# A change to a kernel

A Trainium2 kernel in raw Bass. Each change is traced through the code before it is run; then its result is given, and at the end why.

## The inputs

From the reference program:

~~~python
kernel_name = 'mk_seq_postln_d1_jaxref_r4_62a1d0'
~~~

The reference program's inputs, by name, type and shape:

~~~text
L0_attn_x: float32 [8, 512, 512]
L0_attn_in_proj_w: float32 [1536, 512]
L0_attn_in_proj_b: float32 [1536]
L0_attn_short_w: float32 [1536, 1, 3]
L0_attn_short_b: float32 [1536]
L0_attn_mlp_w0: float32 [64, 3]
L0_attn_mlp_b0: float32 [64]
L0_attn_sin_freq: float32 [1, 64]
L0_attn_mlp_w1: float32 [64, 64]
L0_attn_mlp_b1: float32 [64]
L0_attn_mlp_w2: float32 [64, 64]
L0_attn_mlp_b2: float32 [64]
L0_attn_mlp_w3: float32 [512, 64]
L0_attn_filter_bias: float32 [512]
L0_attn_out_proj_w: float32 [512, 512]
L0_attn_out_proj_b: float32 [512]
L0_ffn_wq_gate: int32 [1408, 512]
L0_ffn_s_gate: float32 [1408]
L0_ffn_wq_up: int32 [1408, 512]
L0_ffn_s_up: float32 [1408]
L0_ffn_wq_down: int32 [512, 1408]
L0_ffn_s_down: float32 [512]
~~~

## The kernel

This version passes the check below. Parts that the changes do not touch are left out, as marked.

~~~python
from contextlib import ExitStack
import concourse.bass as bass
from concourse import mybir
P = 128
NSEQ, L, D = 8, 512, 512
HID = 1408
TB = L // P
CB = D // P
HB = HID // P
TAPS = 3
ORDER = 64
HALVES = 2 * NSEQ
W = 2 * P
EPS = 1e-5
ZERO_POINT = 128.0
V, X1, X0 = 0, 1, 2
COLS = {V: 2, X1: 1, X0: 0}
MAGIC = 12582912.0
TWO_PI = 6.283185307179586
TWO_PI_HI = 6.28125
PI_BELOW = 3.1415925
LN1, LN2 = 0, 1
F32 = mybir.dt.float32
F32R = mybir.dt.float32r
F16 = mybir.dt.float16
BF16 = mybir.dt.bfloat16
I32 = mybir.dt.int32
ALU = mybir.AluOpType
ACT = mybir.ActivationFunctionType
NFLOAT, NGATE, NCODE = 18, 24, 35
def unit(n, beat):
    m, q = (n - 4, HB - 2 + beat) if beat < 2 else (n - 3, beat - 2)
    return (m, q) if 0 <= m < HALVES else None
def before(m, q):
    return (m, q - 1) if q else (m - 1, HB - 1)
PAIRS_OF_BEAT = [[(0, 0)], [(0, 1), (0, 2)], [(0, 3)], [(1, 1)], [(1, 2)], [(1, 3)], [(2, 2)], [(2, 3)], [(3, 3)], [], []]
PROJECTION_OF_BEAT = {1: (0, V), 2: (0, X1), 3: (1, V), 4: (1, X1), 5: (0, X0), 6: (1, X0)}
INVERSE_OF_BEAT = {2: 0, 5: 1, 8: 2}
SPECTRUM_OF_BEAT = {0: (0, 1), 3: (2,), 6: (3,)}
def shared(n, beat):
    ips, out, steps = n < HALVES, 0 <= n - 2 < HALVES, []
    if beat == 0 and 0 <= n - 3 < HALVES:
        steps += [("x2t", n - 3, 0), ("x2t", n - 3, 1)]
    if beat in (6, 7) and out:
        steps += [("op", n - 2, beat - 6)]
    if beat in PROJECTION_OF_BEAT and ips:
        steps += [("ip", n, *PROJECTION_OF_BEAT[beat])]
    if beat in (7, 8) and ips:
        steps += [("tv", n, beat - 7)]
    if beat == 1 and out:
        steps += [("iv", n - 2, 3)]
    if beat in INVERSE_OF_BEAT and 1 <= n <= HALVES:
        steps += [("iv", n - 1, INVERSE_OF_BEAT[beat])]
    if beat in (9, 10) and n > 0 and n % 2 == 1 and n + 1 < HALVES:
        steps += [("xt", (n + 1) // 2, 2 * (beat - 9) + b) for b in range(2)]
    return steps
READER = {"ip": "conv", "iv": "z", "op": "ln1", "tv": "vsplit", "xt": "xsplit", "x2t": "x2split"}
def readers(products):
    steps = []
    for kind, *at in products:
        steps += [(READER[kind], *at)]
        if kind == "ip" and at[2] == X1:
            steps += [("v1", at[0], at[1])]
    return steps
def beat_steps(n, beat):
    convs, out, ffn = 1 <= n <= HALVES, 0 <= n - 2 < HALVES, 0 <= n - 3 < HALVES
    done = 0 <= n - 4 < HALVES
    u = unit(n, beat)
    steps = []
    if u:
        steps += [("gu", *u)]
    earlier = shared(n, beat - 1) if beat else shared(n - 1, HB - 1)
    steps += readers([p for p in earlier if p[0] != "x2t"]) + shared(n, beat)
    if beat in SPECTRUM_OF_BEAT and convs:
        steps += [("fw", n - 1, j) for j in SPECTRUM_OF_BEAT[beat]]
    if beat == 0 and ffn:
        steps += readers(shared(n, beat))
    products = [(n - 1, j, i) for j, i in PAIRS_OF_BEAT[beat]] if convs else []
    if u:
# ... lines 80 to 96 left out
    elif beat == 2 and n - 4 == HALVES - 1:
        steps += [("dn", HALVES - 1, HB - 1)]
    if u:
        steps += [("wdload", *u)]
    if beat == 4 and done:
        steps += [("stat", LN2, n - 4, 0), ("stat", LN2, n - 4, 1), ("var", LN2, n - 4)]
    if beat == 5 and done:
        steps += [("norm", LN2, n - 4)]
        steps += [("store", n - 4, 0), ("store", n - 4, 1)]
    if beat == 5 and out:
        steps += [("resid", n - 2, 0), ("resid", n - 2, 1)]
    if beat in (7, 8) and out:
        steps += [("stat", LN1, n - 2, beat - 7)]
    if beat == 8 and out:
        steps += [("var", LN1, n - 2)]
    if beat == 9 and out:
        steps += [("norm", LN1, n - 2)]
    for i, ready in enumerate((1, 4, 7, 9)):
        if beat == ready and convs:
            steps += [("psplit", n - 1, i)]
    if beat == 10 and n % 2 == 1 and n + 3 < HALVES:
        steps += [("xload", (n + 3) // 2, tb) for tb in range(TB)]
    return steps
def setup_steps(n, beat):
    steps = []
    if n == 0:
        steps += [("stage", k) for k in {1: (2, 3), 2: (4, 5), 3: (6, 7), 4: (8,), 5: (9, 10), 6: (11, 12), 7: (13, 14),
                                         8: (15, 16), 9: (17,)}.get(beat, ())]
        steps += {1: [("net", 1)], 2: [("net", 2)], 3: [("kmm", d) for d in range(TB)],
                  5: [("spec", 0, 0), ("spec", 0, 1)], 6: [("spec", 1, 0), ("spec", 1, 1)],
                  7: [("spec", 2, 0), ("spec", 2, 1)], 9: [("spec", 3, 0), ("spec", 3, 1)]}.get(beat, [])
    if n in (1, 2):
        k = 2 * (11 * (n - 1) + beat - 2)
        steps += [("code", c) for c in (k, k + 1) if 0 <= c < NCODE]
    return steps
def program():
    steps = [("xt", 0, 0), ("xt", 0, 1), ("xsplit", 0, 0), ("xsplit", 0, 1), ("stage", 0), ("xt", 0, 2), ("xt", 0, 3),
             ("xsplit", 0, 2), ("xsplit", 0, 3), ("stage", 1), ("net", 0)]
    for n in range(HALVES + 4):
        for beat in range(HB):
            steps += beat_steps(n, beat) + setup_steps(n, beat)
    return steps
def count(steps, *kinds):
    return {s: k for k, s in enumerate(s for s in steps if s[0] in kinds)}
def build(nc, x, win, wout, wg, wu, wd, fwd, shifted, inv, decay, z_pos, w0, w1, w2, w3, net_cols, fbias,
          conv_w, conv_cols, gate_cols, up_cols, down_row, out_row, identity, out):
    ctx = ExitStack()
    with ctx:
        def sb(name, shape, dt):
            return ctx.enter_context(nc.sbuf_tensor(name, shape, dt))
        def sem(name):
            return ctx.enter_context(nc.semaphore(name))
        steps = program()
        use = count(steps, "xt", "ip", "tv", "iv", "op", "x2t")
# ... lines 151 to 160 left out
        ident = sb("ident", [P, P], F32)
        down_scale = sb("down_scale", [P, D], F32)
        out_bias = sb("out_bias", [P, D], F32)
        taps = sb("taps", [P, 12, TAPS], F32)
        in_out_bias = sb("in_out_bias", [P, 2, 12], F32)
        conv_bias = sb("conv_bias", [P, TAPS, 12], F32)
        gate_scale, up_scale = (sb(f"{n}_scale", [P, HB], F32) for n in ("gate", "up"))
        net = sb("net", [ORDER, 4], F32)
        small_w = sb("small_w", [ORDER, 3, ORDER], F32)
        minus_half = sb("minus_half", [P, 2], F32)
        xstage = sb("xstage", [P, TB, D], F32)
        xT_hi, xT_lo = (sb(f"xT_{n}", [P, CB, L], F32R) for n in ("hi", "lo"))
        cv = sb("cv", [P, 2, L], F32)
        cx1 = sb("cx1", [P, L], F32)
        cx0 = sb("cx0", [P, CB, L], F32)
        vT_hi, vT_lo = (sb(f"vT_{n}", [P, TB, W], F32R) for n in ("hi", "lo"))
        acc = sb("acc", [P, TB, 2, W], F32)
        acc_hi, acc_lo = (sb(f"acc_{n}", [P, 2, 2, W], F32R) for n in ("hi", "lo"))
        tmp = sb("tmp", [P, 4, 2, W], F32)
        za_hi, za_lo = (sb(f"za_{n}", [P, 2, L], F32R) for n in ("hi", "lo"))
        zb_hi, zb_lo = (sb(f"zb_{n}", [P, 2, 2, P], F32R) for n in ("hi", "lo"))
        x2 = sb("x2", [P, TB, D], F32)
        x2T_hi, x2T_lo = (sb(f"x2T_{n}", [P, CB, L], F16) for n in ("hi", "lo"))
        hid = sb("hid", [P, 2, W], F32)
        hid_hi, hid_lo = (sb(f"hid_{n}", [P, 2, W], F32R) for n in ("hi", "lo"))
        stats = sb("stats", [P, 2, 2, 6], F32)
        moments = sb("moments", [P, 2, 2, 2], F32)
        var_eps, rstd, shift = (sb(n, [P, 2, 2], F32) for n in ("var_eps", "rstd", "shift"))
        gate_up = [ctx.enter_context(nc.psum_tensor(f"gate_up{n}", [P, 2, W], F32)) for n in range(2)]
        down = [ctx.enter_context(nc.psum_tensor(f"down{n}", [P, D], F32)) for n in range(2)]
        spectrum = [ctx.enter_context(nc.psum_tensor(f"spectrum{n}", [P, 2, W], F32)) for n in range(2)]
        bank = [ctx.enter_context(nc.psum_tensor(f"bank{n}", [P, D], F32)) for n in range(2)]
        wd_scratch = nc.dram_tensor("wd_scratch", (HID, D), F32).ap()
        consts_in, taps_in, late_in, decay_in = sem("consts_in"), sem("taps_in"), sem("late_in"), sem("decay_in")
        staged = [sem(f"staged{n}") for n in range(4)]
        code_in = [sem(f"code_in{n}") for n in range(4)]
        wd_saved = [sem(f"wd_saved{n}") for n in range(4)]
        wd_in = [sem(f"wd_in{n}") for n in range(3)]
        x_in = [sem(f"x_in{n}") for n in range(TB)]
        res_in = [sem(f"res_in{n}") for n in range(TB)]
        stored = [sem(f"stored{n}") for n in range(TB)]
        stage_hi, stage_used, code_done = sem("stage_hi"), sem("stage_used"), sem("code_done")
        bias_step, half_set = sem("bias_step"), sem("half_set")
        net_mm, net_step, net_sin = sem("net_mm"), sem("net_step"), sem("net_sin")
        k_mm, k_done, filt_mm, filt_done = sem("k_mm"), sem("k_done"), sem("filt_mm"), sem("filt_done")
        bank_ready, spectrum_ready = sem("bank_ready"), sem("spectrum_ready")
        gate_up_ready, down_done = sem("gate_up_ready"), sem("down_done")
        bank_read, made_done = sem("bank_read"), sem("made_done")
        temp_added = sem("temp_added")
# ... lines 210 to 213 left out
        res_biased, x2_hi_done = sem("res_biased"), sem("x2_hi_done")
        silu_done, h_done, h_hi_done, h_lo_done = sem("silu_done"), sem("h_done"), sem("h_hi_done"), sem("h_lo_done")
        ln_stat, ln_mean, ln_var, ln_rstd, ln_shift, ln_done = (
            [sem(f"ln{w}_{n}") for w in (1, 2)] for n in ("stat", "mean", "var", "rstd", "shift", "done"))
        def f32(ap):
            return ap.bitcast(F32)
        def flat(ap):
            return ap.rearrange("p a b -> p (a b)")
        def rows(kb):
            return slice(kb * P, (kb + 1) * P)
        floats = []
# ... lines 225 to 235 left out
        def float_slot(k):
            src, hi, _ = floats[k]
            if len(src.shape) == 3:
                return x2[:, k % 4, :].rearrange("p (a c) -> p a c", a=2)
            return x2[:, k % 4, :src.shape[-1]]
        codes, down_code = [], {}
        for a in range(0, HID, D):
            b = min(a + D, HID)
            for src, dst in ((wg, wg_sb), (wu, wu_sb)):
                for kb in range(CB):
                    codes.append((src[rows(kb), a:b], b - a, dst[:, kb, a:b]))
            for j in range(a // P, b // P):
                down_code[j] = len(codes)
                codes.append((wd[rows(j), :], D, None))
        code_slots = [flat(x2T_lo[:, 0:2, :].bitcast(F32)), flat(x2T_lo[:, 2:4, :].bitcast(F32)), x2[:, 2, :], x2[:, 3, :]]
        saves_before = [[sum(codes[c][2] is None for c in range(n, k, 4)) for k in range(NCODE + 1)] for n in range(4)]
        assert len(floats) == NFLOAT and len(codes) == NCODE
        gate_codes = {0: down_code[0], 4: down_code[4], 8: down_code[8]}
        fwd_shifted = x2T_hi[:, :, :].bitcast(F32)
        filter_k = acc[:, :, :, :].rearrange("p d r c -> p d (r c)")
        arg = flat(tmp[:ORDER, 0, :, :]).rearrange("p (a b) -> p a b", a=4)
        turns = flat(tmp[:ORDER, 1, :, :]).rearrange("p (a b) -> p a b", a=4)
        def temp_of(step):
            return tmp[:, temp[step] % 4, :, :]
        def z_of(n, i):
            if n % 2 == 0:
                return za_hi[:, :, rows(i)], za_lo[:, :, rows(i)]
            return zb_hi[:, i % 2, :, :], zb_lo[:, i % 2, :, :]
        def pair_block(m, b):
            return 2 * (m % 2) + b
        block = ctx.enter_context(nc.Block())
        @block.sync
        def _(sp):
            def load_x(s, tb):
                if s:
                    sp.wait_ge(bank_ready, use["xt", s - 1, tb] + 1)
                row = (s * TB + tb) * P
                sp.dma_start(xstage[:, tb, :], x[row:row + P, :]).then_inc(x_in[tb], 16)
            def load_float(k):
                if k >= 4:
                    sp.wait_ge(stage_used, k - 3)
                sp.dma_start(float_slot(k), floats[k][0]).then_inc(staged[k % 4], 16)
            def load_code(k):
                src, cols, _ = codes[k]
                n = k % 4
                if k < 4 and n >= 2:
                    sp.wait_ge(stage_used, NFLOAT)
                elif k >= 4 and codes[k - 4][2] is None:
                    sp.wait_ge(wd_saved[n], 16 * saves_before[n][k])
                elif k >= 4:
                    sp.wait_ge(code_done, k - 3)
                sp.dma_start(code_slots[n][:, :cols].bitcast(I32), src).then_inc(code_in[n], 16)
            def load_down(index):
                j, n = index % HB, index % 3
                if index < HB:
                    sp.wait_ge(wd_saved[down_code[j] % 4], 16 * saves_before[down_code[j] % 4][down_code[j] + 1])
                if index >= 3:
                    sp.wait_ge(down_done, index - 2)
                sp.dma_start(f32(wd_sb[:, n, :]), wd_scratch[rows(j), :]).then_inc(wd_in[n], 16)
            load_x(0, 0)
            load_x(0, 1)
# ... lines 297 to 299 left out
            load_float(1)
            sp.dma_start(small_w[:, 1, :], w1).then_inc(consts_in, 16)
            sp.dma_start(small_w[:, 2, :], w2).then_inc(consts_in, 16)
            for k in range(2, 7):
                load_float(k)
            sp.dma_start(fwd_shifted[:, 0, :], fwd).then_inc(decay_in, 16)
            sp.dma_start(fwd_shifted[:, 1, :], shifted).then_inc(decay_in, 16)
            for k in range(7, NFLOAT):
                load_float(k)
            for tb in range(TB):
                load_x(1, tb)
            sp.wait_ge(k_mm, TB)
            sp.dma_start(down_scale[:, :], down_row).then_inc(late_in, 16)
            sp.dma_start(out_bias[:, :], out_row).then_inc(late_in, 16)
            for k in range(NCODE):
                load_code(k)
            for kind, *at in steps:
                if kind == "xload":
                    load_x(*at)
                elif kind == "wdload":
                    m, q = at
                    index = HB * m + q
                    for n in ((0, 1, 2) if index == 0 else (index + 2,)):
                        if n < HB * HALVES:
                            load_down(n)
                elif kind == "store":
                    m, b = at
                    tb = pair_block(m, b)
                    sp.wait_ge(ln_done[LN2], 2 * m + b + 1)
                    row = (m // 2 * TB + tb) * P
                    sp.dma_start(out[row:row + P, :], x2[:, tb, :]).then_inc(stored[tb], 16)
                elif kind == "resid":
                    m, b = at
                    tb = pair_block(m, b)
                    if m >= 2:
                        sp.wait_ge(stored[tb], 16 * (m // 2))
                    elif m == 1:
                        sp.wait_ge(code_done, NCODE)
                        sp.wait_ge(wd_saved[2], 16 * saves_before[2][NCODE])
                        sp.wait_ge(wd_saved[3], 16 * saves_before[3][NCODE])
                    row = (m // 2 * TB + tb) * P
                    sp.dma_start(x2[:, tb, :], x[row:row + P, :]).then_inc(res_in[tb], 16)
            for tb in range(TB):
                sp.wait_ge(stored[tb], 16 * NSEQ)
        @block.scalar
        def _(act):
            A = nc.scalar.activation
            act.dma_start(ident[:, :], identity).then_inc(taps_in, 16)
            act.dma_start(taps[:, :, :], conv_w).then_inc(taps_in, 16)
            act.dma_start(in_out_bias[:, :, :], conv_cols).then_inc(taps_in, 16)
# ... lines 350 to 353 left out
            act.dma_start(net[:, :], net_cols).then_inc(consts_in, 16)
            act.dma_start(out_bias[:ORDER, :], w3).then_inc(consts_in, 16)
            for d in range(TB):
                act.dma_start(filter_k[:, d, :], decay[rows(d), :]).then_inc(decay_in, 16)
            act.dma_start(flat(tmp[:1, 2, :, :]), fbias).then_inc(decay_in, 16)
            for kind, *at in steps:
                if kind == "stage":
# ... lines 361 to 367 left out
                elif kind == "spec":
                    d, r = at
                    act.wait_ge(filt_mm, 2 * d + r + 1)
                    A(filt[:, d, r, :], flat(spectrum[r][:, :, :]), ACT.Copy).then_inc(filt_done, 1)
                elif kind == "code":
                    k, = at
# ... lines 374 to 387 left out
                elif kind == "conv":
# ... lines 389 to 399 left out
                    for a, b in ((0, 1), (1, 2), (2, L)):
                        last = A(dst[:, a:b], bank[k % 2][:, a:b], ACT.Identity, scale=taps[:, q, 2:3],
                                 bias=conv_bias[:, min(a, 2), q:q + 1])
                    last.then_inc(tap2_done, 1)
                elif kind == "vsplit":
                    n, jp = at
                    k = use["tv", n, jp]
                    act.wait_ge(bank_ready, k + 1)
                    if n > 0:
                        act.wait_ge(spectrum_ready, TB * (n - 1) + 2 * jp + 2)
                    A(flat(vT_hi[:, 2 * jp:2 * jp + 2, :]), bank[k % 2][:, :], ACT.Copy).then_inc(v_hi_done, 1)
                elif kind == "psplit":
                    n, i = at
                    act.wait_ge(temp_added, temp["mul", n, i, i, 1] + 1)
                    if 4 * n + i >= 2:
                        act.wait_ge(bank_ready, use["iv", n - (i < 2), (i + 2) % 4] + 1)
                    A(acc_hi[:, i % 2, :, :], acc[:, i, :, :], ACT.Copy).then_inc(acc_hi_done, 1)
                elif kind == "z":
                    n, i = at
                    act.wait_ge(bank_read, use["iv", n, i] + 1)
                    s, h = n // 2, n % 2
                    if h == 0 and s > 0:
                        act.wait_ge(bank_ready, use["op", 2 * (s - 1) + i // 2, i % 2] + 1)
                    elif h == 1 and i >= 2:
                        act.wait_ge(bank_ready, use["op", 2 * s, i - 2] + 1)
                    elif h == 1 and s > 0:
                        act.wait_ge(bank_ready, use["op", 2 * s - 1, i] + 1)
                    A(z_of(n, i)[0], cx0[:, 2 * h:2 * h + 2, rows(i)], ACT.Copy).then_inc(z_hi_done, 1)
                elif kind == "norm":
                    w, m = at
                    act.wait_ge(ln_shift[w], m + 1)
                    for b in range(2):
                        tb = pair_block(m, b)
                        A(x2[:, tb, :], x2[:, tb, :], ACT.Identity, scale=rstd[:, w, b:b + 1],
                          bias=shift[:, w, b:b + 1]).then_inc(ln_done[w], 1)
                elif kind == "x2split":
                    m, b = at
                    k = use["x2t", m, b]
                    act.wait_ge(bank_ready, k + 1)
                    if m >= 2:
                        act.wait_ge(gate_up_ready, HB * (m - 1))
                    src = bank[k % 2][:, :].rearrange("p (c t) -> p c t", c=CB)
                    A(x2T_hi[:, :, rows(pair_block(m, b))], src, ACT.Copy).then_inc(x2_hi_done, 1)
                elif kind == "silu":
                    m, q = at
                    k = HB * m + q
                    act.wait_ge(gate_up_ready, k + 1)
                    if k >= 2:
                        act.wait_ge(h_lo_done, k - 1)
                    A(hid[:, k % 2, :], gate_up[k % 2][:, 0, :], ACT.Silu, scale=gate_scale[:, q:q + 1]).then_inc(silu_done, 1)
                elif kind == "hhi":
                    m, q = at
# ... lines 452 to 457 left out
        def _(pool):
            G = nc.gpsimd
            G.memset(minus_half[:, :], -0.5).then_inc(half_set, 1)
            for kind, *at in steps:
                if kind == "v1":
                    n, c = at
                    pool.wait_ge(bank_read, use["ip", n, c, X1] + 1)
                    G.tensor_tensor(cv[:, c, :], cv[:, c, :], cx1[:, :], ALU.mult).then_inc(v1_done, 1)
                elif kind == "acc":
                    n, j, i, part = at
                    first, second = ("mul", n, j, i, 0), ("mul", n, j, i, 1)
                    if part == 0 and j:
                        pool.wait_ge(made_done, made[first] + 1)
                        pool.wait_ge(temp_added, temp["mul", n, j - 1, i, 1] + 1)
                        G.tensor_tensor(acc[:, i, :, :], acc[:, i, :, :], temp_of(first), ALU.add).then_inc(temp_added, 1)
                    elif part:
                        pool.wait_ge(made_done, made[second] + 1)
                        if j:
                            pool.wait_ge(temp_added, temp[first] + 1)
                        t = temp_of(second)
                        G.tensor_tensor(acc[:, i, 0, :], acc[:, i, 0, :], t[:, 1, :], ALU.subtract)
                        G.tensor_tensor(acc[:, i, 1, :], acc[:, i, 1, :], t[:, 0, :], ALU.add).then_inc(temp_added, 1)
                elif kind == "psplit":
                    n, i = at
                    pool.wait_ge(acc_hi_done, TB * n + i + 1)
                    G.tensor_tensor(acc_lo[:, i % 2, :, :], acc[:, i, :, :], f32(acc_hi[:, i % 2, :, :]), ALU.subtract)\
                     .then_inc(acc_lo_done, 1)
                elif kind == "z":
                    n, i = at
                    h = n % 2
                    hi, lo = z_of(n, i)
                    pool.wait_ge(z_hi_done, TB * n + i + 1)
                    G.tensor_tensor(lo, cx0[:, 2 * h:2 * h + 2, rows(i)], f32(hi), ALU.subtract).then_inc(z_lo_done, 1)
                elif kind == "resid":
                    m, b = at
                    tb = pair_block(m, b)
                    pool.wait_ge(res_in[tb], 16 * (m // 2 + 1))
                    if m == 0:
                        pool.wait_ge(late_in, 32)
                    G.tensor_tensor(x2[:, tb, :], x2[:, tb, :], out_bias[:, :], ALU.add).then_inc(res_biased, 1)
                elif kind == "x2add":
                    m, b = at
                    tb = pair_block(m, b)
                    pool.wait_ge(made_done, made["ln2", m, b] + 1)
                    G.tensor_tensor(x2[:, tb, :], x2[:, tb, :], flat(temp_of(("ln2", m, b))), ALU.add).then_inc(temp_added, 1)
                elif kind == "var":
                    w, m = at
                    pool.wait_ge(ln_var[w], m + 1)
                    pool.wait_ge(ln_done[w], 2 * m)
                    G.tensor_tensor(rstd[:, w, :], var_eps[:, w, :], minus_half[:, :], ALU.pow).then_inc(ln_rstd[w], 1)
        @block.vector
        def _(dve):
            Vv = nc.vector
            TT, STT, TS = Vv.tensor_tensor, Vv.scalar_tensor_tensor, Vv.tensor_scalar
            dve.wait_ge(taps_in, 80)
            done = 0
            for row, tap, base in ((0, 2, in_out_bias[:, 1, :]), (1, 1, conv_bias[:, 0, :]), (2, 0, conv_bias[:, 1, :])):
                TT(conv_bias[:, row, :], in_out_bias[:, 0, :], taps[:, :, tap], ALU.mult).then_inc(bias_step, 1)
                dve.wait_ge(bias_step, done + 1)
                TT(conv_bias[:, row, :], conv_bias[:, row, :], base, ALU.add).then_inc(bias_step, 1)
                dve.wait_ge(bias_step, done + 2)
                done += 2
            for kind, *at in steps:
                if kind == "stage":
                    k, = at
                    dve.wait_ge(stage_hi, k + 1)
                    _, hi, lo = floats[k]
                    TT(lo, float_slot(k), f32(hi), ALU.subtract).then_inc(stage_used, 1)
                elif kind == "net":
                    layer, = at
# ... lines 528 to 577 left out
                elif kind == "mul":
# ... lines 579 to 588 left out
                    else:
                        if temp[step] >= 4:
                            dve.wait_ge(temp_added, temp[step] - 3)
                        dst = temp_of(step)
                    k_part = filt[:, i - j, part:part + 1, h * W:(h + 1) * W].to_broadcast([P, 2, W])
                    TT(dst, spectrum[j % 2][:, :, :], k_part, ALU.mult).then_inc(made_done, 1)
                elif kind == "z":
                    n, i = at
                    h = n % 2
                    k = use["iv", n, i]
                    dve.wait_ge(bank_ready, k + 1)
                    dve.wait_ge(bank_read, use["ip", n, 1, X0] + 1)
                    y = cx0[:, 2 * h:2 * h + 2, rows(i)]
                    TT(y, bank[k % 2][:, :W].rearrange("p (c t) -> p c t", c=2), y, ALU.mult).then_inc(bank_read, 1)
                elif kind == "ln1":
                    m, b = at
                    k = use["op", m, b]
                    tb = pair_block(m, b)
                    dve.wait_ge(bank_ready, k + 1)
                    dve.wait_ge(res_biased, 2 * m + b + 1)
                    TT(x2[:, tb, :], bank[k % 2][:, :], x2[:, tb, :], ALU.add).then_inc(bank_read, 1)
                elif kind == "ln2":
                    m, b = at
                    dve.wait_ge(down_done, HB * (m + 1))
                    if m == 0:
                        dve.wait_ge(late_in, 32)
                    step = ("ln2", m, b)
                    dve.wait_ge(temp_added, temp[step] - 3)
                    TT(flat(temp_of(step)), down[b][:, :], down_scale[:, :], ALU.mult).then_inc(made_done, 1)
                elif kind == "stat":
                    w, m, b = at
                    if w == LN1:
                        dve.wait_ge(bank_read, use["op", m, b] + 1)
                    else:
                        dve.wait_ge(temp_added, temp["ln2", m, b] + 1)
                    Vv.bn_stats(stats[:, w, b, :], x2[:, pair_block(m, b), :]).then_inc(ln_stat[w], 1)
                elif kind == "var":
                    w, m = at
                    for b in range(2):
                        dve.wait_ge(ln_stat[w], 2 * m + b + 1)
                        Vv.bn_aggr(moments[:, w, b, :], stats[:, w, b, :]).then_inc(ln_mean[w], 1)
                    dve.wait_ge(ln_mean[w], 2 * m + 2)
                    TS(var_eps[:, w, :], moments[:, w, :, 1], EPS, None, ALU.add).then_inc(ln_var[w], 1)
                elif kind == "norm":
                    w, m = at
# ... lines 634 to 636 left out
                elif kind == "x2split":
# ... lines 638 to 640 left out
                    if m == 0:
                        dve.wait_ge(code_done, NCODE)
                        dve.wait_ge(wd_saved[0], 16 * saves_before[0][NCODE])
                        dve.wait_ge(wd_saved[1], 16 * saves_before[1][NCODE])
                    src = bank[k % 2][:, :].rearrange("p (c t) -> p c t", c=CB)
                    ts = rows(pair_block(m, b))
                    TT(x2T_lo[:, :, ts], src, x2T_hi[:, :, ts], ALU.subtract).then_inc(bank_read, 1)
                elif kind == "hmul":
                    m, q = at
# ... lines 650 to 659 left out
        def _(pe):
            mm = nc.tensor.matmul
            def three(out_ap, terms):
                last, n = None, len(terms)
                for k, (ah, al, bh, bl) in enumerate(terms):
                    mm(out_ap, ah, bh, start=k == 0, stop=False)
                    mm(out_ap, ah, bl, start=False, stop=False)
                    last = mm(out_ap, al, bh, start=False, stop=k == n - 1)
                return last
            def free_bank(k):
                if k >= 2:
                    pe.wait_ge(bank_read, k - 1)
                return bank[k % 2]
            pe.wait_ge(taps_in, 80)
            for kind, *at in steps:
# ... lines 675 to 687 left out
                elif kind == "spec":
                    d, r = at
                    if d == 0:
                        pe.wait_ge(k_done, TB + 1)
                        pe.wait_ge(decay_in, 16 * (TB + 3))
                    else:
                        pe.wait_ge(filt_done, 2 * d + r - 1)
                    dst, cs = flat(spectrum[r][:, :, :]), rows(r)
                    last = mm(dst, fwd_shifted[:, 0, cs], filter_k[:, d, :], start=True, stop=d == 0)
                    if d:
                        last = mm(dst, fwd_shifted[:, 1, cs], filter_k[:, d - 1, :], start=False, stop=True)
                    last.then_inc(filt_mm, 1)
                elif kind == "ip":
                    n, c, t = at
                    k = use["ip", n, c, t]
                    dst = free_bank(k)
                    if n < 2:
                        pe.wait_ge(stage_used, (0, 7)[n] + 2 * t + 2)
                    if n % 2 == 0 and (c, t) == (0, V):
                        pe.wait_ge(bank_read, use["xt", n // 2, TB - 1] + 1)
                    at0 = COLS[t] * D + (2 * (n % 2) + c) * P
                    cs = slice(at0, at0 + P)
                    three(dst[:, :], [(win_hi[:, kb, cs], win_lo[:, kb, cs], xT_hi[:, kb, :], xT_lo[:, kb, :])
                                      for kb in range(CB)]).then_inc(bank_ready, 1)
                elif kind == "xt":
                    s, tb = at
                    k = use["xt", s, tb]
                    dst = free_bank(k)
                    pe.wait_ge(x_in[tb], 16 * (s + 1))
                    for c in range(CB):
                        last = nc.tensor.transpose(dst[:, rows(c)], xstage[:, tb, rows(c)], ident[:, :])
                    last.then_inc(bank_ready, 1)
                elif kind == "tv":
                    n, jp = at
                    k = use["tv", n, jp]
                    dst = free_bank(k)
                    pe.wait_ge(v1_done, 2 * n + 2)
                    for j in range(2):
                        for c in range(2):
                            last = nc.tensor.transpose(dst[:, (2 * j + c) * P:(2 * j + c + 1) * P], cv[:, c, rows(2 * jp + j)],
                                                       ident[:, :])
                    last.then_inc(bank_ready, 1)
                elif kind == "fw":
                    n, j = at
                    k = TB * n + j
                    pe.wait_ge(bank_read, use["tv", n, j // 2] + 1)
                    if k >= 2:
                        pe.wait_ge(made_done, made["mul", n - (j < 2), (j + 2) % 4, 3, 1] + 1)
                    elif k == 0:
                        pe.wait_ge(filt_done, 2 * TB)
                        pe.wait_ge(stage_used, 7)
                    for r in range(2):
                        last = three(spectrum[k % 2][:, r, :], [(fwd_hi[:, rows(r)], fwd_lo[:, rows(r)], vT_hi[:, j, :],
                                                                 vT_lo[:, j, :])])
                    last.then_inc(spectrum_ready, 1)
                elif kind == "iv":
                    n, i = at
                    k = use["iv", n, i]
                    dst = free_bank(k)
                    pe.wait_ge(acc_lo_done, TB * n + i + 1)
                    if k == use["iv", 0, 0]:
                        pe.wait_ge(stage_used, 14)
                    for c in range(2):
                        cs = rows(c)
                        last = three(dst[:, cs], [(acc_hi[:, i % 2, r, cs], acc_lo[:, i % 2, r, cs], inv_hi[:, r, :],
                                                   inv_lo[:, r, :]) for r in range(2)])
                    last.then_inc(bank_ready, 1)
                elif kind == "op":
                    m, b = at
                    k = use["op", m, b]
                    dst = free_bank(k)
                    tb, s = pair_block(m, b), m // 2
                    pe.wait_ge(z_lo_done, TB * (2 * s + 1) + tb + 1)
                    if m == 0:
                        pe.wait_ge(stage_used, NFLOAT)
                    terms = []
                    for c in range(CB):
                        hi, lo = z_of(c // 2, tb)
                        terms.append((hi[:, c % 2, :], lo[:, c % 2, :], wout_hi[:, c, :], wout_lo[:, c, :]))
                    three(dst[:, :], terms).then_inc(bank_ready, 1)
                elif kind == "x2t":
                    m, b = at
                    k = use["x2t", m, b]
                    dst = free_bank(k)
                    pe.wait_ge(ln_done[LN1], 2 * m + b + 1)
                    for c in range(CB):
                        last = nc.tensor.transpose(dst[:, rows(c)], x2[:, pair_block(m, b), rows(c)], ident[:, :])
                    last.then_inc(bank_ready, 1)
                elif kind == "gu":
                    m, q = at
                    k = HB * m + q
                    if q == 0:
                        pe.wait_ge(bank_read, use["x2t", m, 1] + 1)
                    if m == 0 and q in gate_codes:
                        pe.wait_ge(code_done, gate_codes[q])
                    if k >= 2:
                        pe.wait_ge(h_done, k - 1)
                    ts = slice((m % 2) * W, (m % 2 + 1) * W)
                    for part, w in enumerate((wg_sb, wu_sb)):
                        dst = gate_up[k % 2][:, part, :]
                        for kb in range(CB):
                            mm(dst, w[:, kb, rows(q)], x2T_hi[:, kb, ts], start=kb == 0, stop=False)
                            last = mm(dst, w[:, kb, rows(q)], x2T_lo[:, kb, ts], start=False, stop=kb == CB - 1)
                    last.then_inc(gate_up_ready, 1)
                elif kind == "dn":
                    m, q = at
                    k = HB * m + q
                    pe.wait_ge(h_lo_done, k + 1)
                    pe.wait_ge(wd_in[k % 3], 16 * (k // 3) + 16)
                    if q == 0 and m > 0:
                        pe.wait_ge(made_done, made["ln2", m - 1, 1] + 1)
                    for b in range(2):
                        mm(down[b][:, :], hid_hi[:, k % 2, rows(b)], wd_sb[:, k % 3, :], start=q == 0, stop=False)
                        last = mm(down[b][:, :], hid_lo[:, k % 2, rows(b)], wd_sb[:, k % 3, :], start=False, stop=q == HB - 1)
                    last.then_inc(down_done, 1)
def shape_constants():
    import numpy as np
# ... lines 805 to 822 left out
    def columns(v, n):
        return v.reshape(n, P).T
# ... lines 825 to 837 left out
ORDER_OF_ARGUMENTS = ["x", "win", "wout", "wg", "wu", "wd", "fwd", "shifted", "inv", "decay", "z_pos", "w0", "w1", "w2",
                      "w3", "net_cols", "fbias", "conv_w", "conv_cols", "gate_cols", "up_cols", "down_row", "out_row",
                      "identity"]
def kernel(**inputs):
    import concourse.bacc as _bacc
    from concourse import mybir as _mybir
    from concourse.bass_utils import run_bass_kernel_spmd as _run
    arrays = {**shape_constants(), **layouts(inputs)}
    nc = _bacc.Bacc("TRN2", target_bir_lowering=False, num_devices=1, dynamic_dma_scratch_size=1024)
    args = [nc.dram_tensor(f"in_{n}", arrays[n].shape, _mybir.dt.from_np(arrays[n].dtype), kind="ExternalInput").ap()
            for n in ORDER_OF_ARGUMENTS]
    out = nc.dram_tensor("out", (NSEQ * L, D), _mybir.dt.float32, kind="ExternalOutput").ap()
    build(nc, *args, out)
    r = _run(nc, [{f"in_{n}": arrays[n] for n in ORDER_OF_ARGUMENTS}], core_ids=[0])
    return r.results[0]["out"].reshape(NSEQ, L, D)
~~~

## The check

Each version is built for the chip and then run in the instruction-level simulator with its race detector on. The run must end, and the outputs must be finite and agree with the reference within bounds. A version can fail by a data race, a semaphore race, a deadlock, NaN or inf, wrong values, a read of memory that it has not written, or a refusal by the build. The simulator fills memory that was never written with NaN and refuses most reads of bytes that still belong to an earlier tile. The race detector takes semaphore waits and drains, with what follows from them, as order. Queue order serves between TensorE's matmuls and transposes, except in the row-tile case below; on another engine it does not order a compute instruction's write after an earlier compute instruction's read, whatever the distance. It also counts as data races, when nothing orders them, two engines on one PSUM bank and 32-partition quadrant, reads included; two matmuls from different row tiles of one tiling mode into one bank and quadrant; and two Pool instructions in which different Q7 cores both read or both write the same 16 partitions, the cores being counted from each operand's start partition. A wait on an engine's compute instruction covers its earlier compute instructions. Most reads of SBUF or PSUM bytes last written under another tensor's name are refused, padding included.

## Change 1, to the kernel above

~~~diff
--- before.py
+++ after.py
@@ -27,7 +27,8 @@
 I32 = mybir.dt.int32
 ALU = mybir.AluOpType
 ACT = mybir.ActivationFunctionType
-NFLOAT, NGATE, NCODE = 18, 24, 35
+NFLOAT, NCODE = 18, 35
+SLOTS = 6
 def unit(n, beat):
     m, q = (n - 4, HB - 2 + beat) if beat < 2 else (n - 3, beat - 2)
     return (m, q) if 0 <= m < HALVES else None
@@ -70,7 +71,7 @@
     if u:
         steps += [("gu", *u)]
     earlier = shared(n, beat - 1) if beat else shared(n - 1, HB - 1)
-    steps += readers([p for p in earlier if p[0] != "x2t"]) + shared(n, beat)
+    steps += readers([p for p in earlier if p[0] not in ("xt", "x2t")]) + shared(n, beat)
     if beat in SPECTRUM_OF_BEAT and convs:
         steps += [("fw", n - 1, j) for j in SPECTRUM_OF_BEAT[beat]]
     if beat == 0 and ffn:
@@ -100,10 +101,11 @@
         steps += [("wdload", *u)]
     if beat == 4 and done:
         steps += [("stat", LN2, n - 4, 0), ("stat", LN2, n - 4, 1), ("var", LN2, n - 4)]
-    if beat == 5 and done:
+    if beat == 6 and done:
         steps += [("norm", LN2, n - 4)]
+    if beat == 7 and done:
         steps += [("store", n - 4, 0), ("store", n - 4, 1)]
-    if beat == 5 and out:
+    if beat == 3 and out:
         steps += [("resid", n - 2, 0), ("resid", n - 2, 1)]
     if beat in (7, 8) and out:
         steps += [("stat", LN1, n - 2, beat - 7)]
@@ -111,11 +113,15 @@
         steps += [("var", LN1, n - 2)]
     if beat == 9 and out:
         steps += [("norm", LN1, n - 2)]
+    if beat in (9, 10):
+        steps += readers([p for p in shared(n, beat) if p[0] == "xt"])
     for i, ready in enumerate((1, 4, 7, 9)):
         if beat == ready and convs:
             steps += [("psplit", n - 1, i)]
+    if beat == 9 and n % 2 == 1 and n + 1 < HALVES:
+        steps += [("xload", (n + 1) // 2, tb) for tb in (2, 3)]
     if beat == 10 and n % 2 == 1 and n + 3 < HALVES:
-        steps += [("xload", (n + 3) // 2, tb) for tb in range(TB)]
+        steps += [("xload", (n + 3) // 2, tb) for tb in (0, 1)]
     return steps
 def setup_steps(n, beat):
     steps = []
@@ -168,7 +174,7 @@
         net = sb("net", [ORDER, 4], F32)
         small_w = sb("small_w", [ORDER, 3, ORDER], F32)
         minus_half = sb("minus_half", [P, 2], F32)
-        xstage = sb("xstage", [P, TB, D], F32)
+        xstage = sb("xstage", [P, 2, D], F32)
         xT_hi, xT_lo = (sb(f"xT_{n}", [P, CB, L], F32R) for n in ("hi", "lo"))
         cv = sb("cv", [P, 2, L], F32)
         cx1 = sb("cx1", [P, L], F32)
@@ -179,7 +185,7 @@
         tmp = sb("tmp", [P, 4, 2, W], F32)
         za_hi, za_lo = (sb(f"za_{n}", [P, 2, L], F32R) for n in ("hi", "lo"))
         zb_hi, zb_lo = (sb(f"zb_{n}", [P, 2, 2, P], F32R) for n in ("hi", "lo"))
-        x2 = sb("x2", [P, TB, D], F32)
+        x2 = sb("x2", [P, SLOTS, D], F32)
         x2T_hi, x2T_lo = (sb(f"x2T_{n}", [P, CB, L], F16) for n in ("hi", "lo"))
         hid = sb("hid", [P, 2, W], F32)
         hid_hi, hid_lo = (sb(f"hid_{n}", [P, 2, W], F32R) for n in ("hi", "lo"))
@@ -196,9 +202,9 @@
         code_in = [sem(f"code_in{n}") for n in range(4)]
         wd_saved = [sem(f"wd_saved{n}") for n in range(4)]
         wd_in = [sem(f"wd_in{n}") for n in range(3)]
-        x_in = [sem(f"x_in{n}") for n in range(TB)]
-        res_in = [sem(f"res_in{n}") for n in range(TB)]
-        stored = [sem(f"stored{n}") for n in range(TB)]
+        x_in = [sem(f"x_in{n}") for n in range(2)]
+        res_in = [sem(f"res_in{n}") for n in range(SLOTS)]
+        stored = [sem(f"stored{n}") for n in range(SLOTS)]
         stage_hi, stage_used, code_done = sem("stage_hi"), sem("stage_used"), sem("code_done")
         bias_step, half_set = sem("bias_step"), sem("half_set")
         net_mm, net_step, net_sin = sem("net_mm"), sem("net_step"), sem("net_sin")
@@ -247,7 +253,7 @@
             for j in range(a // P, b // P):
                 down_code[j] = len(codes)
                 codes.append((wd[rows(j), :], D, None))
-        code_slots = [flat(x2T_lo[:, 0:2, :].bitcast(F32)), flat(x2T_lo[:, 2:4, :].bitcast(F32)), x2[:, 2, :], x2[:, 3, :]]
+        code_slots = [flat(x2T_lo[:, 0:2, :].bitcast(F32)), flat(x2T_lo[:, 2:4, :].bitcast(F32)), x2[:, 4, :], x2[:, 5, :]]
         saves_before = [[sum(codes[c][2] is None for c in range(n, k, 4)) for k in range(NCODE + 1)] for n in range(4)]
         assert len(floats) == NFLOAT and len(codes) == NCODE
         gate_codes = {0: down_code[0], 4: down_code[4], 8: down_code[8]}
@@ -261,16 +267,20 @@
             if n % 2 == 0:
                 return za_hi[:, :, rows(i)], za_lo[:, :, rows(i)]
             return zb_hi[:, i % 2, :, :], zb_lo[:, i % 2, :, :]
+        def slot_of(m, b):
+            return (2 * m + b) % SLOTS, (2 * m + b) // SLOTS
         def pair_block(m, b):
             return 2 * (m % 2) + b
         block = ctx.enter_context(nc.Block())
         @block.sync
         def _(sp):
             def load_x(s, tb):
-                if s:
-                    sp.wait_ge(bank_ready, use["xt", s - 1, tb] + 1)
+                if tb >= 2:
+                    sp.wait_ge(bank_ready, use["xt", s, tb - 2] + 1)
+                elif s:
+                    sp.wait_ge(bank_ready, use["xt", s - 1, tb + 2] + 1)
                 row = (s * TB + tb) * P
-                sp.dma_start(xstage[:, tb, :], x[row:row + P, :]).then_inc(x_in[tb], 16)
+                sp.dma_start(xstage[:, tb % 2, :], x[row:row + P, :]).then_inc(x_in[tb % 2], 16)
             def load_float(k):
                 if k >= 4:
                     sp.wait_ge(stage_used, k - 3)
@@ -278,9 +288,7 @@
             def load_code(k):
                 src, cols, _ = codes[k]
                 n = k % 4
-                if k < 4 and n >= 2:
-                    sp.wait_ge(stage_used, NFLOAT)
-                elif k >= 4 and codes[k - 4][2] is None:
+                if k >= 4 and codes[k - 4][2] is None:
                     sp.wait_ge(wd_saved[n], 16 * saves_before[n][k])
                 elif k >= 4:
                     sp.wait_ge(code_done, k - 3)
@@ -306,7 +314,7 @@
             sp.dma_start(fwd_shifted[:, 1, :], shifted).then_inc(decay_in, 16)
             for k in range(7, NFLOAT):
                 load_float(k)
-            for tb in range(TB):
+            for tb in range(2):
                 load_x(1, tb)
             sp.wait_ge(k_mm, TB)
             sp.dma_start(down_scale[:, :], down_row).then_inc(late_in, 16)
@@ -324,23 +332,23 @@
                             load_down(n)
                 elif kind == "store":
                     m, b = at
-                    tb = pair_block(m, b)
+                    slot, _ = slot_of(m, b)
                     sp.wait_ge(ln_done[LN2], 2 * m + b + 1)
-                    row = (m // 2 * TB + tb) * P
-                    sp.dma_start(out[row:row + P, :], x2[:, tb, :]).then_inc(stored[tb], 16)
+                    row = (2 * m + b) * P
+                    sp.dma_start(out[row:row + P, :], x2[:, slot, :]).then_inc(stored[slot], 16)
                 elif kind == "resid":
                     m, b = at
-                    tb = pair_block(m, b)
-                    if m >= 2:
-                        sp.wait_ge(stored[tb], 16 * (m // 2))
-                    elif m == 1:
+                    slot, past = slot_of(m, b)
+                    if past:
+                        sp.wait_ge(stored[slot], 16 * past)
+                    elif m == 2:
                         sp.wait_ge(code_done, NCODE)
                         sp.wait_ge(wd_saved[2], 16 * saves_before[2][NCODE])
                         sp.wait_ge(wd_saved[3], 16 * saves_before[3][NCODE])
-                    row = (m // 2 * TB + tb) * P
-                    sp.dma_start(x2[:, tb, :], x[row:row + P, :]).then_inc(res_in[tb], 16)
-            for tb in range(TB):
-                sp.wait_ge(stored[tb], 16 * NSEQ)
+                    row = (2 * m + b) * P
+                    sp.dma_start(x2[:, slot, :], x[row:row + P, :]).then_inc(res_in[slot], 16)
+            for slot in range(SLOTS):
+                sp.wait_ge(stored[slot], 16 * len(range(slot, 2 * HALVES, SLOTS)))
         @block.scalar
         def _(act):
             A = nc.scalar.activation
@@ -429,8 +437,8 @@
                     w, m = at
                     act.wait_ge(ln_shift[w], m + 1)
                     for b in range(2):
-                        tb = pair_block(m, b)
-                        A(x2[:, tb, :], x2[:, tb, :], ACT.Identity, scale=rstd[:, w, b:b + 1],
+                        slot, _ = slot_of(m, b)
+                        A(x2[:, slot, :], x2[:, slot, :], ACT.Identity, scale=rstd[:, w, b:b + 1],
                           bias=shift[:, w, b:b + 1]).then_inc(ln_done[w], 1)
                 elif kind == "x2split":
                     m, b = at
@@ -490,16 +498,16 @@
                     G.tensor_tensor(lo, cx0[:, 2 * h:2 * h + 2, rows(i)], f32(hi), ALU.subtract).then_inc(z_lo_done, 1)
                 elif kind == "resid":
                     m, b = at
-                    tb = pair_block(m, b)
-                    pool.wait_ge(res_in[tb], 16 * (m // 2 + 1))
+                    slot, past = slot_of(m, b)
+                    pool.wait_ge(res_in[slot], 16 * (past + 1))
                     if m == 0:
                         pool.wait_ge(late_in, 32)
-                    G.tensor_tensor(x2[:, tb, :], x2[:, tb, :], out_bias[:, :], ALU.add).then_inc(res_biased, 1)
+                    G.tensor_tensor(x2[:, slot, :], x2[:, slot, :], out_bias[:, :], ALU.add).then_inc(res_biased, 1)
                 elif kind == "x2add":
                     m, b = at
-                    tb = pair_block(m, b)
+                    slot, _ = slot_of(m, b)
                     pool.wait_ge(made_done, made["ln2", m, b] + 1)
-                    G.tensor_tensor(x2[:, tb, :], x2[:, tb, :], flat(temp_of(("ln2", m, b))), ALU.add).then_inc(temp_added, 1)
+                    G.tensor_tensor(x2[:, slot, :], x2[:, slot, :], flat(temp_of(("ln2", m, b))), ALU.add).then_inc(temp_added, 1)
                 elif kind == "var":
                     w, m = at
                     pool.wait_ge(ln_var[w], m + 1)
@@ -603,10 +611,10 @@
                 elif kind == "ln1":
                     m, b = at
                     k = use["op", m, b]
-                    tb = pair_block(m, b)
+                    slot, _ = slot_of(m, b)
                     dve.wait_ge(bank_ready, k + 1)
                     dve.wait_ge(res_biased, 2 * m + b + 1)
-                    TT(x2[:, tb, :], bank[k % 2][:, :], x2[:, tb, :], ALU.add).then_inc(bank_read, 1)
+                    TT(x2[:, slot, :], bank[k % 2][:, :], x2[:, slot, :], ALU.add).then_inc(bank_read, 1)
                 elif kind == "ln2":
                     m, b = at
                     dve.wait_ge(down_done, HB * (m + 1))
@@ -621,7 +629,7 @@
                         dve.wait_ge(bank_read, use["op", m, b] + 1)
                     else:
                         dve.wait_ge(temp_added, temp["ln2", m, b] + 1)
-                    Vv.bn_stats(stats[:, w, b, :], x2[:, pair_block(m, b), :]).then_inc(ln_stat[w], 1)
+                    Vv.bn_stats(stats[:, w, b, :], x2[:, slot_of(m, b)[0], :]).then_inc(ln_stat[w], 1)
                 elif kind == "var":
                     w, m = at
                     for b in range(2):
@@ -713,9 +721,9 @@
                     s, tb = at
                     k = use["xt", s, tb]
                     dst = free_bank(k)
-                    pe.wait_ge(x_in[tb], 16 * (s + 1))
+                    pe.wait_ge(x_in[tb % 2], 16 * (2 * s + tb // 2 + 1))
                     for c in range(CB):
-                        last = nc.tensor.transpose(dst[:, rows(c)], xstage[:, tb, rows(c)], ident[:, :])
+                        last = nc.tensor.transpose(dst[:, rows(c)], xstage[:, tb % 2, rows(c)], ident[:, :])
                     last.then_inc(bank_ready, 1)
                 elif kind == "tv":
                     n, jp = at
@@ -771,7 +779,7 @@
                     dst = free_bank(k)
                     pe.wait_ge(ln_done[LN1], 2 * m + b + 1)
                     for c in range(CB):
-                        last = nc.tensor.transpose(dst[:, rows(c)], x2[:, pair_block(m, b), rows(c)], ident[:, :])
+                        last = nc.tensor.transpose(dst[:, rows(c)], x2[:, slot_of(m, b)[0], rows(c)], ident[:, :])
                     last.then_inc(bank_ready, 1)
                 elif kind == "gu":
                     m, q = at
~~~

### Trace

1. Hunks in diff order.
- Constants: `NGATE` goes, `SLOTS = 6` arrives.
- `beat_steps`: "xt" products leave the next beat's readers, and their `xsplit` readers now stand in the same beat, 9 or 10.
- `norm` LN2 moves to beat 6, `store` to 7, `resid` to 3.
- `xload`: (n+1)//2 with tb 2, 3 at beat 9; (n+3)//2 with tb 0, 1 at beat 10.
- `xstage` goes from 4 blocks to 2, and `x_in` from 4 to 2 semaphores.
- `x2` goes from 4 to 6 blocks; `res_in` and `stored` become 6 each.
- `code_slots` 2 and 3 become `x2[:, 4]` and `x2[:, 5]`; their wait on `stage_used` goes.
- `load_x` gets new waits and `tb % 2` indices. The prologue calls `load_x(1, tb)` for tb 0 and 1 only.
- `store`, `resid`, `norm`, `x2add`, `ln1`, `stat` and `x2t` index by `slot_of`; `xt` uses `tb % 2`.

2. Space and names. `xstage` loses 2 x 2048 bytes per partition and `x2` gains 2 x 2048, so the sum is unchanged. Semaphores grow by 2 net. No printed line uses `NGATE` other than its definition. Nothing is refused here on the printed lines.

3. `x2` slots. m=0 takes 0,1; m=1 takes 2,3; m=2 takes 4,5; m=3 takes 0,1 with past 1.
- Is slot 0 reused too early? `resid` of m=3 is at n=5 beat 3 and waits `stored[0]` >= 16; the store of m=0 is at n=4 beat 7, earlier in SP's stream. That closes it.
- At m=2 the `elif m == 2` branch waits `code_done` and `wd_saved[2]`, `wd_saved[3]`, the users of slots 4 and 5.
- Final waits: `len(range(slot, 32, 6))` gives 6 for slots 0 and 1 and 5 for the rest, in total 32 stores. This agrees.

4. Code slots. Do floats touch `x2[:, 4]` or `x2[:, 5]`? `float_slot` uses `k % 4`, so only 0 to 3; the removed `stage_used` wait protected nothing that remains. For k=2, 3 no earlier writer exists.

5. Bank order under the moved `xsplit`. At beat 9 the readers of beat 8 (tv, iv) run first, then the two xt and their splits; beat 10 the same with the next two. `bank_read` still counts in `use` order. Does `xsplit` overwrite xT while `ip` reads it? The last `ip` of half n is at beat 6, earlier in PE order, and TensorE matmuls complete in program order according to the Trainium skill (PSUM page), so a split after `bank_ready` of xt comes after them.

6. `xstage` semaphore arithmetic. `xt` waits `x_in[tb % 2]` >= 16*(2s + tb//2 + 1). For (0,0): 16; (0,2): 32; (1,0): 48; (1,2): 64. Loads on `x_in[0]` come in the order (0,0), (0,2), (1,0), (1,2), each waiting for the transpose of the previous one. So one load is in flight per semaphore and the counts fit. The lines holding `load_x(0, 2)` and `load_x(0, 3)` (297 to 299) are left out; their waits need only xt (0,0) and (0,1), which PE runs first.

7. When does SP issue `load_x(1, 2)`? Previously it was in the prologue, before `for k in range(NCODE): load_code(k)`. Now it is the `xload` step of n=1 beat 9: (1+1)//2 = 1, tb 2. That step is inside `for kind, *at in steps`, which SP enters only after all 35 `load_code` calls. Can SP finish those before PE needs block (1,2)?

8. The consumer. `shared(1, 10)` emits ("xt", 1, 2) and ("xt", 1, 3). PE waits there for `x_in[0]` >= 64; with (0,0), (0,2), (1,0) landed it holds 48.

9. The producer's condition. `load_code(k)` for k >= 4 waits either `wd_saved` or `code_done` >= k-3.
- The code list per group is 8 gate/up blocks then the down rows: 12 + 12 + 11 = 35. Down codes are 8–11, 20–23 and 32–34.
- `load_code(20)` looks at `codes[16]`, a gate/up block, and so waits `code_done` >= 17, that is, code 16 finished.
- `load_code(34)` looks at `codes[30]`, also gate/up, and waits `code_done` >= 31.

10. When are codes processed? k = 2*(11*(n-1) + beat - 2). n=1 beat 2: 0,1. n=1 beat 9: 14,15. n=1 beat 10: 16,17, placed after `beat_steps`, hence after the beat-10 `xsplit`. n=2 beat 6: code 30. The "code" branch is on ACT; its body is left out, but Pool and PE show no such branch that could run ahead, and DVE would follow the same step order.

11. Could ACT get past n=1 beat 10 without block (1,2)? If ACT runs `xsplit` (its branch is unseen), it waits for a bank that xt (1,2) fills, with `code_done` at 16, and SP stands at `load_code(20)` wanting 17. If instead only DVE split xT, ACT still cannot get past `conv` at n=2 beat 2, the reader of ip (2, 0, V) of beat 1. Its source bank is filled only by PE, and PE is held in order at xt (1,2). Setup codes before that end with n=2 beat 1: codes 20, 21, so `code_done` at most 22, short of 31. In both readings the cycle stays closed.

12. The cycle in full: PE at xt (1,2) waits for the DMA of `xload` (1,2); SP cannot issue that DMA until `load_code(34)` passes; that needs `code_done` >= 31; code 30 is at n=2 beat 6, behind products that PE issues after xt (1,2). Does another queue issue that x block? The only printed writer of `xstage` is `load_x` on SP, and the prologue range is explicitly 2. Nothing breaks the cycle.

13. Would a later sequence fare better? For s=2, tb 0 and 1 load at n=1 beat 10 and tb 2 and 3 at n=3 beat 9; these would run if SP were past the codes. The fault belongs to s=1 alone.

14. Weighing. Slot reuse, semaphore counts and space closed. The wait cycle at xt (1,2) is met on every schedule, since it depends only on each queue's program order, and it comes before any output is stored. The forecast is a deadlock, with SP in `load_code`, PE at the second pair of transposes of sequence 1, and ACT behind it.

Verdict before the run: it deadlocks (chance of passing: 3 in 100).

### Result

The version deadlocked.

~~~text
DeadlockException: Deadlock detected!
simulate(): machine quiescent with 33 timeline(s) still parked — deadlock:
  core 0 I-138: parked on SemWait { wait: SyncWait { sync_type: semaphore, id: 135, ant_name: Some("code_done"), wait_mode: sem_ge_imm, wait_value: Some(17), wait_reg: None }, receive_overhead_ns: 0 }
  core 0 I-3207: parked on SemWait { wait: SyncWait { sync_type: semaphore, id: 150, ant_name: Some("made_done"), wait_mode: sem_ge_imm, wait_value: Some(22), wait_reg: None }, receive_overhead_ns: 35 }
  core 0 I-4789: parked on SemWait { wait: SyncWait { sync_type: semaphore, id: 152, ant_name: Some("x_hi_done"), wait_mode: sem_ge_imm, wait_value: Some(7), wait_reg: None }, receive_overhead_ns: 7 }
[cut]
~~~

## Trying a fix

Steps 7 to 12 found it. The message's first line is SP in `load_code(20)`, wanting `code_done` 17; step 12's cycle starts there, not at `load_code(34)`. `x_hi_done` 7 fits the split of block (1,2). Issuing sequence 1's tb 2 and 3 among the codes breaks it.

~~~diff
--- before.py
+++ after.py
@@ -119,5 +119,5 @@
         if beat == ready and convs:
             steps += [("psplit", n - 1, i)]
-    if beat == 9 and n % 2 == 1 and n + 1 < HALVES:
+    if beat == 9 and n % 2 == 1 and 1 < n < HALVES - 1:
         steps += [("xload", (n + 1) // 2, tb) for tb in (2, 3)]
     if beat == 10 and n % 2 == 1 and n + 3 < HALVES:
@@ -321,4 +321,7 @@
             sp.dma_start(out_bias[:, :], out_row).then_inc(late_in, 16)
             for k in range(NCODE):
+                if k == 18:
+                    load_x(1, 2)
+                    load_x(1, 3)
                 load_code(k)
             for kind, *at in steps:
~~~

Before `load_code(18)`, SP has issued codes 0 to 17, enough for n=1 through beat 10. The two x loads wait only for the beat-9 transposes, so no new cycle appears. Each block is still loaded once, in the same semaphore order. The dropped `stage_used` wait also ordered float reads before `resid`; waits on later bank work should cover that. Left-out branches and the cut message leave some risk of a hidden fault. Chance of passing: 86 in 100.

The patched version deadlocked.

~~~text
DeadlockException: Deadlock detected!
simulate(): machine quiescent with 32 timeline(s) still parked — deadlock:
  core 0 I-1001: parked on DeviceAcquire { device: Engine { engine: Activation, component: WAIT_STAGE }, role: OTHER, parts: DeviceParts { mask: 65535, mode: 0 } }
  core 0 I-170: parked on SemWait { wait: SyncWait { sync_type: semaphore, id: 135, ant_name: Some("code_done"), wait_mode: sem_ge_imm, wait_value: Some(31), wait_reg: None }, receive_overhead_ns: 0 }
  core 0 I-3234: parked on SemWait { wait: SyncWait { sync_type: semaphore, id: 121, ant_name: Some("res_in0"), wait_mode: sem_ge_imm, wait_value: Some(16), wait_reg: None }, receive_overhead_ns: 8 }
  core 0 I-4861: parked on SemWait { wait: SyncWait { sync_type: semaphore, id: 145, ant_name: Some("bank_ready"), wait_mode: sem_ge_imm, wait_value: Some(35), wait_reg: None }, receive_overhead_ns: 11 }
[cut]
~~~

### A second try, on top of the first

The first cycle is gone: SP has moved from `code_done` 17 to 31. A second fault, hidden until now, shows. The other readable waits are `res_in0` 16 and `bank_ready` 35; the message is cut. Moving `resid` to beat 3 parks Pool at n=2 on slot 0. Its beat-4 `psplit` (1, 1) never runs, so `acc_lo_done` stays low and PE cannot make the iv (1, 1) of beat 5. That product is use 34, hence `bank_ready` 35. Its z readers stand at beat 6 before codes 30 and 31, so ACT likely stops there. SP in `load_code(34)` needs code 30, and the `resid` loads of m=0 follow all codes. At beat 5 the Pool wait stood after that `psplit`. Issuing these two loads before code 18 keeps beat 3; the wait for `NFLOAT` restores the explicit order against the float slots.

~~~diff
--- before.py
+++ after.py
@@ -324,4 +324,7 @@
                     load_x(1, 2)
                     load_x(1, 3)
+                    sp.wait_ge(stage_used, NFLOAT)
+                    for b in range(2):
+                        sp.dma_start(x2[:, b, :], x[rows(b), :]).then_inc(res_in[b], 16)
                 load_code(k)
             for kind, *at in steps:
@@ -340,5 +343,5 @@
                     row = (2 * m + b) * P
                     sp.dma_start(out[row:row + P, :], x2[:, slot, :]).then_inc(stored[slot], 16)
-                elif kind == "resid":
+                elif kind == "resid" and at[0]:
                     m, b = at
                     slot, past = slot_of(m, b)
~~~

Both loads go out around n=1 beat 9, so Pool's beat-3 wait at n=2 no longer depends on code 34. `stage_used` reaches 18 at n=0 beat 9, so the new wait closes no cycle. Slots 0 and 1 hold only floats before, codes use 4 and 5, and each `res_in` count stays the same. Later SP loads in the step loop meet their consumers from n=3 on. The left-out branches remain the main risk, for a race more than for a third cycle. Chance of passing: 88 in 100.

The patched version passed the check.

The run confirms that both cycles are gone on the simulator; no chip ran it. The patch cures them and keeps beat 3. Code loads 18 to 34 now stand behind waits for the beat-9 transposes. `load_code(18)` already waits for code 14, whose step follows the beat-9 splits; if ACT runs those splits, as `x_hi_done` suggests (the branch is left out), that adds no order. No run tested the `stage_used` wait alone, so its need is not proven. The first try added no cycle, as it said, but it missed the `resid` cycle that change 1 had already made. Where ACT stopped was guessed from left-out lines. Moving `resid` back to beat 5 would likely serve too, untried.

## Why change 1 failed

The rule comes from the code: each engine walks `steps` in its own program order, and a load that SP issues in its step loop comes after everything in its prologue. No prologue wait may need work that depends on such a load. Before the change, the prologue loaded all four blocks of sequence 1 ahead of the codes.

The same rule decides the second fault. The `resid` loads of m=0 always followed the codes. What protected them was the place of Pool's wait: at beat 5, the Pool work that the last code load depends on was already done. Moving a consumer's wait earlier on an in-order queue puts it ahead of that work.

A chip would likely hang too (not run): the Trainium skill's hang page lists unsatisfiable semaphore waits as a cause.

The trace in hindsight. The forecast was right, and by the real cause of the first stop; steps 7 to 12 decided it and hold. Steps 6, 10 and 11 rested on left-out lines, and step 11 covered both readings of the `xsplit` branch.

The trace named no second fault. Step 3 checked when the slots of `resid` are free, but did not ask when SP can issue the m=0 loads that Pool now awaits at n=2 beat 3. Step 4 weighed the removed `stage_used` wait for the code slots only; it had also ordered the `resid` loads of m=0 after the float reads of slots 0 and 1. The patched version puts an explicit wait there.

To carry over. When a change moves a DMA from a queue's prologue into its step loop, or moves the wait for a DMA to an earlier step, check every wait that the issuing queue must pass before that DMA, and whether any needs work that depends on it or stands behind the moved wait.
